# A change to a kernel

A Trainium2 kernel in raw Bass. Each change is traced through the code before it is run; then its result is given, and at the end why.

## The inputs

From the reference program:

~~~python
kernel_name = 'mk_vit_tower_d2_tok_img1024_r4_1f72a9'
~~~

The reference program's inputs, by name, type and shape:

~~~text
x: float32 [64, 3, 168, 168]
L0_tok_pixel_masks: float32 [4, 1, 168, 168]
L0_tok_conv_w: float32 [256, 3, 14, 14]
L0_tok_class_emb: float32 [256]
L0_tok_la_ln_q_g: float32 [256]
L0_tok_la_ln_q_b: float32 [256]
L0_tok_la_wq: float32 [256, 256]
L0_tok_la_ln_kv_g: float32 [256]
L0_tok_la_ln_kv_b: float32 [256]
L0_tok_la_wkv: float32 [256, 512]
L0_tok_la_proj_w: float32 [256, 256]
L0_tok_la_proj_b: float32 [256]
L0_tok_ga_ln_q_g: float32 [256]
L0_tok_ga_ln_q_b: float32 [256]
L0_tok_ga_wq: float32 [256, 256]
L0_tok_ga_ln_kv_g: float32 [256]
L0_tok_ga_ln_kv_b: float32 [256]
L0_tok_ga_wkv: float32 [256, 512]
L0_tok_ga_proj_w: float32 [256, 256]
L0_tok_ga_proj_b: float32 [256]
L0_tok_mod_w: float32 [256, 256]
L0_tok_mod_b: float32 [256]
L0_attn_W_Iq: float32 [128, 256]
L0_attn_W_Ik: float32 [128, 256]
L0_attn_W_Iw: float32 [4, 256]
L0_attn_gate_bias: float32 [4]
L0_attn_head_importance_bias: float32 [16]
L0_attn_W_q: float32 [256, 256]
L0_attn_W_k: float32 [256, 256]
L0_attn_W_v: float32 [256, 256]
L0_attn_W_gv: float32 [256, 256]
L0_attn_W_go: float32 [256, 256]
L0_attn_W_o: float32 [256, 256]
L0_ffn_g1: float32 [256]
L0_ffn_g2: float32 [256]
L0_ffn_Wq: float32 [256, 256]
L0_ffn_Wkc: float32 [64, 256]
L0_ffn_Wvc: float32 [64, 256]
L0_ffn_Wo: float32 [256, 256]
L0_ffn_Wr: float32 [8, 256]
L0_ffn_expert_bias: float32 [8]
L0_ffn_sW1: float32 [256, 256]
L0_ffn_sW2: float32 [256, 256]
L0_ffn_sW3: float32 [256, 256]
L0_ffn_eW1: float32 [8, 256, 256]
L0_ffn_eW2: float32 [8, 256, 256]
L0_ffn_eW3: float32 [8, 256, 256]
L1_attn_W_Q: float32 [8, 256, 32]
L1_attn_W_K: float32 [8, 256, 32]
L1_attn_W_V: float32 [8, 256, 32]
L1_attn_W_G: float32 [256, 256]
L1_attn_W_O: float32 [256, 256]
L1_attn_gn_weight: float32 [256]
L1_attn_gn_bias: float32 [256]
L1_ffn_W1: float32 [1024, 256]
L1_ffn_b1: float32 [1024]
L1_ffn_W2: float32 [256, 1024]
L1_ffn_b2: float32 [256]
~~~

## The kernel

This version passes the check below. Parts that the changes do not touch are left out, as marked.

~~~python
from contextlib import ExitStack
import numpy as np
import concourse.bass as bass
from concourse import mybir
F32 = mybir.dt.float32
ALU = mybir.AluOpType
ACT = mybir.ActivationFunctionType
AX = mybir.AxisListType
P = 128
B = 64
HB = B // 2
T = 17
# ... lines 13 to 16 left out
NJ = 9
ITERS = 8
XC = NJ * P
# ... lines 20 to 22 left out
NT = B * T
NH = HB * T
NWH = HB * HW
CH = NH // 2
LC = NWH // 2
QC = C // 4
FIXED = T * 256 + T * T * 4 + NJ * C + 2 * T * 16
# ... lines 30 to 33 left out
EPS_LN = 1e-5
# ... lines 35 to 49 left out
def build(nc, a, out):
    ctx = ExitStack()
    with ctx:
# ... lines 53 to 55 left out
        def sem(name):
            if name not in sems:
                sems[name] = ctx.enter_context(nc.semaphore(name))
            return sems[name]
        ps = ctx.enter_context(nc.psum_tensor("ps", [P, 8, 512], F32))
        hT, xT, yT, oT = (sb(n, [P, 2, NT]) for n in ("hT", "xT", "yT", "oT"))
# ... lines 62 to 90 left out
        prodW = take(NJ * C)
# ... lines 92 to 100 left out
        kv_flat = take(NJ * 2 * KVS)
        kv_raw = kv_flat.rearrange("p (j s n) -> p j s n", j=NJ, s=2)
# ... lines 103 to 114 left out
        sc = take(NJ * 8)
# ... lines 116 to 168 left out
        NORMS = [("lnga", 0), ("ln0", 0), ("lnga", 1), ("ln0", 1), ("ln1", 0), ("rms1", 0), ("rms2", 0),
                 ("ln2", 0), ("ln1", 1), ("rms1", 1), ("rms2", 1), ("ln2", 1), ("ln3", 0), ("ln3", 1)]
        NORM_BANKS = {"lnga": X4, "ln0": X4, "ln1": Y4, "rms1": Y4, "rms2": Y4, "ln2": X4, "ln3": X4}
# ... lines 172 to 179 left out
        def _(sp):
# ... lines 181 to 206 left out
            for g in range(XRING, ITERS * NCG):
                sp.wait_ge(sem("conv_evac"), 2 * (g - XRING) + 2)
                load_x(g)
            sp.wait_ge(sem("win_done"), ITERS)
# ... lines 211 to 226 left out
            for s in range(2):
                for c in range(2):
                    sp.wait_ge(sem("final"), 4 * s + 2 * c + 2)
                    load(out[:, :, cols(s, c)], hT[:, :, cols(s, c)], "out_done")
            sp.wait_ge(sem("out_done"), 64)
        @block.tensor
        def _(pe):
# ... lines 234 to 255 left out
            def conv(i, beside=None):
                for g in range(2 * NCG):
                    c, m = g // 2, g % 2
                    r = (NCG * i + c) % XRING
                    if m == 0:
                        pe.wait_ge(sem(f"x_in{r}"), 32 * ((NCG * i + c) // XRING + 1))
                    after(pe, "conv_evac", 6 * i + g - 1)
                    for kk in range(4):
                        mm(ps[:, g % 2, 0:CONV_N], w_conv[:, kk, m * P:(m + 1) * P],
                           x_main[r][:, kk, :], start=(kk == 0), stop=False)
                    mm(ps[:, g % 2, 0:CONV_N], w_convr[0:K_REST, m * P:(m + 1) * P],
                       x_rest[r][0:K_REST, :], start=False, stop=True).then_inc(sem("conv_ready"), 1)
                    if beside and g in beside:
                        beside[g]()
            def window_kv(i, drained=()):
                waits(drained)
                for j in range(NJ):
                    if j % 3 == 0:
                        pe.wait_ge(sem("conv_evac"), 6 * i + 2 * (j // 3) + 2)
                    b = 2 + 2 * (j % 2)
                    after(pe, "kv_evac", 9 * i + j - 1)
                    for s in range(2):
                        for kk in range(2):
                            last = mm(ps[:, b + s, 0:KVN], patch_emb[:, kk, j * P:(j + 1) * P],
                                      w_kvc[:, kk, s, 0:KVN], start=(kk == 0), stop=(kk == 1))
                    last.then_inc(sem("kv_ready"), 1)
                pe.wait_ge(sem("sums_ready"), i + 1)
                after(pe, "win_done", i - 1)
                st = ps[:, 6 + i % 2, :]
                for j in range(NJ):
                    mm(st[:, 300 + j:301 + j], sq_sum[:, j * P:(j + 1) * P], avg[:, 0:1], start=True, stop=True)
                mm(st[:, 309:310], rsq_sum, avg[:, 0:1], start=True, stop=True)
                for kk in range(2):
# ... lines 289 to 295 stand in the diff
                        for m in range(2):
                            last = nc.tensor.transpose(ps[:, X4[g], (2 * i + m) * P:(2 * i + m + 1) * P],
                                                       aggW[:, 2 * g + i, m * P:(m + 1) * P], ident[:, :])
                    last.then_inc(sem("aggT_ready"), 1)
            def linear(name, s, w, src, n, banks, src_ready, drained=(), used=None):
                waits(drained)
                for c in range(2):
                    waits(src_ready(c))
                    for m in range(2):
                        for k in range(2):
                            last = mm(ps[:, banks[2 * c + m], 0:n], w[:, k, m * P:(m + 1) * P],
                                      src[:, k, cols(s, c, n)], start=(k == 0), stop=(k == 1))
                        last.then_inc(sem(name + "_ready"), 1)
            def norm_stats(name, s, src, n, src_ready, drained=()):
                banks = NORM_BANKS[name]
                waits(drained)
                for c in range(2):
                    waits(src_ready(c))
                    if not name.startswith("rms"):
                        for k in range(2):
                            mm(ps[:, banks[2 * c], 0:n], avg[:, :], src[:, k, cols(s, c, n)],
                               start=(k == 0), stop=(k == 1))
                    after(pe, *norm(name, s, "sq", c + 1))
                    for k in range(2):
                        last = mm(ps[:, banks[2 * c + 1], 0:n], avg[:, :], sqb[:, spot(name, s, c) % 2, k, 0:n],
                                  start=(k == 0), stop=(k == 1))
                    last.then_inc(sem("norm_stat"), 1)
            def to_images(name, s, w, src, n, nt, banks, src_ready, drained=()):
                groups = (nt + 1) // 2
                waits(drained)
# ... lines 326 to 333 left out
                                          src[:, k, s * NH + t * HB:s * NH + (t + 1) * HB], w[:, k, q, :],
                                          start=(k == 0), stop=(k == 1), skip_group_check=True)
                    last.then_inc(sem(name + "_ready"), 1)
            spread = ident[:, :].rearrange("p (m r b) -> p r m b", m=2, r=2)
            def to_channels(name, s, src, nt, banks, ready, drained=()):
                waits(drained)
                pe.wait_ge(sem(ready), s + 1)
                for g in range((nt + 7) // 8):
                    for t in range(8 * g, min(8 * g + 8, nt)):
                        for r in range(2):
                            last = mm(ps[64 * r:64 * r + 64, banks[g], (t % 8) * QC:(t % 8 + 1) * QC]
                                      .rearrange("p (m b) -> p m b", m=2),
                                      src[:, t, 0:QC], spread[:, r], start=True, stop=True, skip_group_check=True)
                    last.then_inc(sem(name + "_ready"), 1)
            def token_ready(name, s, n=CH):
                return lambda t: [norm(name, s, "out", min(2, ((t + 1) * HB - 1) // n + 1))]
            def local_output(s):
                agg_transposes(s)
                linear("proj", s, w_proj, xT, LC, X4, lambda c: [("aggT_used", 2 * s + c + 1)],
                       [("w_tok_in", 80), ("aggT_used", 2 * s + 2)])
            def patch_output(s):
# ... lines 355 to 361 stand in the diff
                    last = mm(ps[:, 2, 0:2], avg[:, :], small[:, 2 * k:2 * k + 2], start=(k == 0), stop=(k == 1))
                last.then_inc(sem("cls_stat"), 1)
            def class_query():
                pe.wait_ge(sem("cls_bcast"), 1)
                pe.wait_ge(sem("w_tok_in"), 80)
                for q in range(4):
                    for k in range(2):
                        last = mm(ps[32 * q:32 * q + 32, 3, 0:QC], small[:, 16 + 64 * k:16 + 64 * k + 32],
                                  w_gq[:, k, q, :], start=(k == 0), stop=(k == 1))
                last.then_inc(sem("gq_ready"), 1)
            def global_kv(s):
                to_images("gkv", s, w_gkv, xT, 128, HW, X4, lambda t: [("lnga_aff", 2 * s + t // 8 + 1)],
                          [norm("lnga", s, "out", 2)])
            def class_output(s):
                to_channels("gagg", s, small[:, 272:336].unsqueeze(1), 1, X4, "gatt_done", [("gkv_used", 8 * s + 8), ("kv_evac", NJ * 6)])
                pe.wait_ge(sem("gagg_used"), s + 1)
                for m in range(2):
                    for k in range(2):
                        last = mm(ps[:, 3 + m, 0:HB], w_gproj[:, k, m * P:(m + 1) * P],
                                  oT[:, k, s * NH:s * NH + HB], start=(k == 0), stop=(k == 1))
                    last.then_inc(sem("gproj_ready"), 1)
            def ln0_stats(s):
                norm_stats("ln0", s, hT, CH, lambda c: [], [("h_tok", 4 * s + 4), ("h_cls", 2 * s + 2)])
            def att0_qkv(s):
                to_images("qkv0", s, w_qkvg, xT, 256, T, X4, token_ready("ln0", s),
                          [("w_attn_in", 48), norm("ln0", s, "out", 2)])
            def att0_gate(s):
                linear("go", s, w_go, xT, CH, X4, lambda c: [], [("qkv0_used", 9 * s + 9)])
            def of_tokens(ap, i):
                return ap.rearrange("p (t b) -> p b t", b=HB)[:, i, :]
            def att0_channels(s):
                to_channels("att0", s, qkv(s, 256), T, Y4, "att0_done", [("win_done", ITERS), ("moe_used", 4 * s)])
            def att0_output(s):
                linear("wo", s, w_o, oT, CH, Y4, lambda c: [("att0_gated", 2 * s + c + 1)], [("att0_used", 3 * s + 3)])
                norm_stats("ln1", s, hT, CH, lambda c: [("wo_used", 4 * s + 2 * c + 2)], [("wo_used", 4 * s + 4)])
            def mqa_scores(s):
                t_ = mqa_of[s]
                linear("mq", s, w_mq, yT, CH, Y4, lambda c: [norm("rms1", s, "out", c + 1)],
                       [norm("ln1", s, "out", 2), ("w_ffn_in", 48)])
                pe.wait_ge(sem("mq_used"), 4 * s + 3)
                for c in range(2):
                    for k in range(2):
                        last = mm(ps[:, Y4[c], 0:CH], w_mk[:, k, :], yT[:, k, cols(s, c)],
                                  start=(k == 0), stop=(k == 1))
                    last.then_inc(sem("mk_ready"), 1)
                for g in range(8):
                    for k in range(2):
                        for j in range(4):
                            last = mm(ps[32 * j:32 * j + T, Y4[2], g * QC:(g + 1) * QC],
                                      of_tokens(yT[:, k, s * NH:(s + 1) * NH], 4 * g + j), w_mv[:, k, :],
# ... lines 412 to 443 left out
            def att1_output(s):
                linear("mo", s, w_mo, oT, CH, Y4, lambda c: [("att1_used", 4 * s + 4)])
                norm_stats("rms2", s, xT, CH, lambda c: [("mo_used", 4 * s + 2 * c + 2)], [("mo_used", 4 * s + 4)])
            def router(s):
                after(pe, *norm("rms2", s, "out", 2))
                for t in range(5):
                    n = min(P, NH - t * P)
                    for k in range(2):
                        c0 = s * NH + t * P
                        last = mm(ps[0:n, Y4[0], t * NEXP:(t + 1) * NEXP], yT[:, k, c0:c0 + n], w_r[:, k, :],
# ... lines 454 to 467 left out
            def experts(s, c, drained=()):
                base = 36 * s + 18 * c
                waits(drained)
                after(pe, "moe_used", 4 * s + 2 * c)
                for n in range(18 + 2):
                    if n < 18:
# ... lines 474 to 476 left out
                        for w in range(2):
                            for k in range(2):
                                last = mm(ps[:, 2 + 2 * (n % 2) + w, 0:CH], w_exp[:, e, w, k, m * P:(m + 1) * P],
                                          yT[:, k, cols(s, c)], start=(k == 0), stop=(k == 1))
# ... lines 481 to 492 left out
            def retention_stats(s):
                norm_stats("ln2", s, hT, CH, lambda c: [("moe_used", 4 * s + 2 * c + 2)])
            def retention_qkv(s):
                to_images("qkv2", s, w_l1qkv, xT, 192, T, X4, token_ready("ln2", s),
                          [("w_l1_in", 128), norm("ln2", s, "out", 2)])
            def retention_gate(s):
                linear("g", s, w_l1g, xT, CH, X4, lambda c: [], [("qkv2_used", 9 * s + 9)])
# ... lines 500 to 505 left out
                linear("l1o", s, w_l1o, oT, CH, Y4, lambda c: [("att2_gated", 2 * s + c + 1)],
                       [("att2_used", 3 * s + 3), ("gam_used", 1)])
            def mlp(s):
                pe.wait_ge(sem("tern_done"), 1)
                norm_stats("ln3", s, hT, CH, lambda c: [("l1o_used", 4 * s + 2 * c + 2)],
                           [("qkv2_used", 18), ("g_used", 8), ("l1o_used", 4 * s + 4)])
                after(pe, *norm("ln3", s, "out", 2))
                for c in range(2):
                    k0 = 2 * s + c
                    for f in range(8):
                        after(pe, "hid_done", 8 * k0 + f - 3)
                        for k in range(2):
                            last = mm(ps[:, Y4[f % 4], 0:CH], w_t1[:, k, f * P:(f + 1) * P],
                                      xT[:, k, cols(s, c)], start=(k == 0), stop=(k == 1))
                        last.then_inc(sem("fc1_ready"), 1)
                    pe.wait_ge(sem("hid_done"), 8 * k0 + 8)
                    for m in range(2):
                        for f in range(8):
                            last = mm(ps[:, X4[2 * c + m], 0:CH], w_t2[:, f, m * P:(m + 1) * P],
                                      hid[:, c, f, :], start=(f == 0), stop=(f == 7))
                        last.then_inc(sem("fc2_ready"), 1)
            pe.wait_ge(sem("w_conv_in"), 32)
# ... lines 528 to 541 stand in the diff
            window_kv(7)
            local_output(1)
            patch_output(1)
            lnga_stats(1)
            global_kv(1)
            att0_channels(0)
            class_output(1)
            ln0_stats(1)
            att0_output(0)
            att0_qkv(1)
            mqa_scores(0)
            att0_gate(1)
            mqa_weigh(0)
            att1_output(0)
            router(0)
            combine(0)
            experts(0, 0)
            experts(0, 1)
            att0_channels(1)
            retention_stats(0)
            att0_output(1)
            retention_qkv(0)
# ... lines 564 to 570 left out
            experts(1, 1)
            att2_channels(0)
            retention_stats(1)
            att2_output(0)
            retention_qkv(1)
            retention_gate(1)
            mlp(0)
            att2_channels(1)
            att2_output(1)
            mlp(1)
        @block.scalar
        def _(act):
            A = nc.scalar.activation
            def waits(pairs):
                for s, value in pairs:
                    after(act, s, value)
            def window_rstd(i):
                act.wait_ge(sem("var10"), i + 1)
                A(st10, st10, ACT.Ln).then_inc(sem("ln10"), 1)
                act.wait_ge(sem("ln10"), i + 1)
                A(st10, st10, ACT.Exp, scale=-0.5).then_inc(sem("rstd10"), 1)
# ... lines 592 to 598 stand in the diff
                    act.wait_ge(sem("conv_ready"), 6 * i + g + 1)
                    if g == 0:
# ... lines 601 to 612 stand in the diff
                    act.wait_ge(sem("kv_ready"), 9 * i + j + 1)
                    b = 2 + 2 * (j % 2)
                    A(kv_raw[:, j, :, 0:KVN], ps[:, b:b + 2, 0:KVN], ACT.Copy).then_inc(sem("kv_evac"), 1)
                    if beside and j in beside:
                        beside[j]()
            def norm_act(name, s, src, n, src_ready, drained=()):
                banks = NORM_BANKS[name]
                waits(drained)
                for c in range(2) if name != "rms1" else ():
                    waits(src_ready(c))
                    after(act, "norm_stat", norm(name, s, "stat", c + 1)[1] - 2)
                    A(sqb[:, spot(name, s, c) % 2, :, 0:n], src[:, :, cols(s, c, n)],
                      ACT.Square).then_inc(sem("norm_sq"), 1)
                if not name.startswith("rms"):
                    for c in range(2):
                        after(act, *norm(name, s, "stat", c + 1))
                        after(act, "norm_out", spot(name, s, c) - 1)
                        A(lnv[:, spot(name, s, c) % 2, 0:n], ps[:, banks[2 * c], 0:n],
                          ACT.Square).then_inc(sem("norm_mu2"), 1)
                for c in range(2):
                    r = lnv[:, spot(name, s, c) % 2, 0:n]
# ... lines 634 to 646 left out
                    else:
                        last = A(to, src, ACT.Copy)
                    last.then_inc(sem(name + "_used"), 1)
            def channels_evac(name, s, banks):
                for g in range(3):
                    n = min(8, T - 8 * g)
                    act.wait_ge(sem(name + "_ready"), 3 * s + g + 1)
                    c0 = s * NH + 8 * g * HB
                    A(oT[:, :, c0:c0 + n * HB].rearrange("p m (t b) -> p m t b", t=n),
                      ps[:, banks[g], 0:n * QC].rearrange("p (t m b) -> p m t b", t=n, m=2),
                      ACT.Copy).then_inc(sem(name + "_used"), 1)
            def local_output(s):
                for g in range(2):
                    act.wait_ge(sem("aggT_ready"), 2 * s + g + 1)
                    c0 = s * NH + 2 * g * P
                    A(xT[:, :, c0:c0 + 2 * P].rearrange("p m (i n) -> p m i n", i=2),
                      ps[:, X4[g], :].rearrange("p (i m n) -> p m i n", i=2, m=2),
                      ACT.Copy).then_inc(sem("aggT_used"), 1)
            def patch_output(s):
                for c in range(2):
                    for m in range(2):
# ... lines 668 to 673 stand in the diff
                    for m in range(2):
                        y = xT[:, m, cols(s, c, LC)]
                        last = A(y, y, ACT.Identity, bias=v("ga_ln_kv_b", m), scale=v("ga_ln_kv_g", m))
                    last.then_inc(sem("lnga_aff"), 1)
            def class_norm():
                act.wait_ge(sem("cls_var"), 1)
                A(small[:, 8:9], small[:, 8:9], ACT.Ln).then_inc(sem("cls_ln"), 1)
                act.wait_ge(sem("cls_ln"), 1)
                A(small[:, 8:9], small[:, 8:9], ACT.Exp, scale=-0.5).then_inc(sem("cls_rstd"), 1)
            def global_kv(s):
                if s == 1:
                    act.wait_ge(sem("win_done"), ITERS)
                images_evac("gkv", s, qkv(s, 128), 128, HW, X4)
            def ga_exp(s):
                act.wait_ge(sem("gsc_max"), s + 1)
                A(gs, gs, ACT.Exp, scale=C ** -0.5).then_inc(sem("gsc_exp"), 1)
            def class_output(s):
                act.wait_ge(sem("gagg_ready"), s + 1)
                A(oT[:, :, s * NH:s * NH + HB], ps[:, 2, 0:QC].rearrange("p (m b) -> p m b", m=2),
                  ACT.Copy).then_inc(sem("gagg_used"), 1)
            def ln0(s):
                norm_act("ln0", s, hT, CH, lambda c: [("h_tok", 4 * s + 4), ("h_cls", 2 * s + 2)])
            def att0_qkv(s):
                act.wait_ge(sem("gatt_done"), s + 1)
                images_evac("qkv0", s, qkv(s, 256), 256, T, X4, gate=True)
            def att0_gate(s):
                for c in range(2):
                    for m in range(2):
                        act.wait_ge(sem("go_ready"), 4 * s + 2 * c + m + 1)
                        A(yT[:, m, cols(s, c)], ps[:, X4[2 * c + m], 0:CH], ACT.Sigmoid).then_inc(sem("go_used"), 1)
# ... lines 704 to 708 left out
            def att0_output(s):
                norm_act("ln1", s, hT, CH, lambda c: [("wo_used", 4 * s + 2 * c + 2)])
                norm_act("rms1", s, xT, CH, lambda c: [])
# ... lines 712 to 723 left out
            def mqa_exp(s):
                t_ = mqa_of[s]
                act.wait_ge(sem("att1_max"), s + 1)
                A(t_.p3[:, :, 0:T], t_.p3[:, :, 0:T], ACT.Exp, scale=QC ** -0.5).then_inc(sem("att1_exp"), 1)
# ... lines 728 to 739 left out
            def att1_output(s):
                norm_act("rms2", s, xT, CH, lambda c: [("mo_used", 4 * s + 2 * c + 2)])
# ... lines 742 to 758 left out
            def retention_stats(s):
                norm_act("ln2", s, hT, CH, lambda c: [("moe_used", 4 * s + 2 * c + 2)])
            def retention_qkv(s):
                images_evac("qkv2", s, qkv(s, 192), 192, T, X4)
            def retention_gate(s):
                for c in range(2):
                    for m in range(2):
                        act.wait_ge(sem("g_ready"), 4 * s + 2 * c + m + 1)
                        A(yT[:, m, cols(s, c)], ps[:, X4[2 * c + m], 0:CH], ACT.Silu).then_inc(sem("g_used"), 1)
            def group_norm(s):
                act.wait_ge(sem("gn_var"), s + 1)
                A(S[:, 0:34], S[:, 0:34], ACT.Ln).then_inc(sem("gn_ln"), 1)
                act.wait_ge(sem("gn_ln"), s + 1)
                A(S[:, 0:34], S[:, 0:34], ACT.Exp, scale=-0.5).then_inc(sem("gn_rstd"), 1)
            def mlp(s):
                norm_act("ln3", s, hT, CH, lambda c: [("l1o_used", 4 * s + 2 * c + 2)])
                for c in range(2):
                    k0 = 2 * s + c
                    for f in range(8):
                        act.wait_ge(sem("fc1_ready"), 8 * k0 + f + 1)
                        if f == 0:
                            after(act, "fc2_ready", 2 * k0 - 2)
                        A(hid[:, c, f, :], ps[:, Y4[f % 4], 0:CH], ACT.Relu,
                          bias=v("b1", f)).then_inc(sem("hid_done"), 1)
            def ln_exp_table():
                nc.scalar.preload_act_table_set("natural_log_exp_and_others")
            ln_exp_table()
# ... lines 786 to 799 stand in the diff
            conv_evac(7)
            kv_evac(7)
            att_exp("att0", 0, 4, 16 ** -0.5)
            window_rstd(7)
# ... lines 804 to 809 stand in the diff
            class_output(1)
            ln0(1)
# ... lines 812 to 820 stand in the diff
            combine(0)
            experts(0, 0, 8, lambda: att_exp("att0", 1, 4, 16 ** -0.5))
            experts(0, 1)
            ln_exp_table()
            att0_channels(1)
            retention_stats(0)
            att0_output(1)
            retention_qkv(0)
            mqa_scores(1)
            mqa_exp(1)
            mqa_weigh(1)
            retention_gate(0)
            ln_exp_table()
            att1_output(1)
            router(1)
            combine(1)
            experts(1, 0)
            experts(1, 1, 7, lambda: group_norm(0))
            ln_exp_table()
            channels_evac("att2", 0, Y4)
            retention_stats(1)
            retention_qkv(1)
            retention_gate(1)
            ln_exp_table()
# ... lines 845 to 849 left out
        def _(dve):
# ... lines 851 to 889 left out
            sc3 = sc.rearrange("p (j h) -> p j h", j=NJ)
            def window_sums(i):
                s, r = i // 4, i % 4
                dve.wait_ge(sem("conv_evac"), 6 * i + 6)
                after(dve, "stat_ready", i)
                link(V.tensor_reduce(red_sq, patch_emb.rearrange("p m (j n) -> p m n j", j=NJ), AX.X, ALU.add))
                link(V.tensor_scalar(red, red_sq, 1.0 / NJ, None, ALU.mult))
                V.tensor_copy(yT[:, :, s * NH + r * P:s * NH + (r + 1) * P], red)
# ... lines 898 to 900 left out
            def window_scores(i):
                dve.wait_ge(sem("stat_ready"), i + 1)
                dve.wait_ge(sem("kv_evac"), 9 * i + 9)
                st = ps[:, 6 + i % 2, :]
                V.tensor_copy(mean10[:, 0:NJ], kv_raw[:, :, 0, C])
                link(V.tensor_copy(mean10[:, NJ:NJ + 1], st[:, C:C + 1]))
                link(V.tensor_tensor(mean10, mean10, mean10, ALU.mult))
                link(V.tensor_tensor(st10, st[:, 300:310], mean10, ALU.subtract))
                V.tensor_scalar(st10, st10, 0.0, EPS_LN, ALU.max, ALU.add).then_inc(sem("var10"), 1)
                dve.wait_ge(sem("rstd10"), i + 1)
                link(V.scalar_tensor_tensor(out=q_win, in0=st[:, 0:C], scalar=st10[:, NJ:NJ + 1],
                                            in1=bias_row[:, 2 * C:3 * C], op0=ALU.mult, op1=ALU.add))
                prod3 = prodW.rearrange("p (j n) -> p j n", j=NJ)
                V.tensor_tensor(qk_tmp, q_win, bias_row[:, 0:C], ALU.mult)
                link(V.tensor_tensor(prod3, kv_raw[:, :, 0, 0:C],
                                     q_win.unsqueeze(1).to_broadcast([P, NJ, C]), ALU.mult))
                V.tensor_reduce(qb8, qk_tmp.rearrange("p (h d) -> p h d", h=8), AX.X, ALU.add)
                link(V.tensor_reduce(sc, prodW.rearrange("p (a d) -> p a d", d=32), AX.X, ALU.add))
                r9 = st10[:, 0:NJ].unsqueeze(2).to_broadcast([P, NJ, 8])
                link(V.tensor_tensor(sc3, sc3, r9, ALU.mult))
                link(V.tensor_tensor(sc3, sc3, qb8.unsqueeze(1).to_broadcast([P, NJ, 8]), ALU.add))
                link(V.tensor_reduce(sm8, sc.rearrange("p (j h) -> p h j", j=NJ), AX.X, ALU.max))
                V.tensor_tensor(sc3, sc3, sm8.unsqueeze(1).to_broadcast([P, NJ, 8]),
                                ALU.subtract).then_inc(sem("sc_max"), 1)
# ... lines 925 to 931 stand in the diff
                link(V.tensor_tensor(sc3, sc3, qb8.unsqueeze(1).to_broadcast([P, NJ, 8]), ALU.mult))
                link(V.tensor_tensor(sc3, sc3, r9, ALU.mult))
                link(V.tensor_tensor(prodW.rearrange("p (j h d) -> p j h d", j=NJ, h=8),
                                     kv_raw[:, :, 1, 0:C].rearrange("p j (h d) -> p j h d", h=8),
                                     sc3.unsqueeze(3).to_broadcast([P, NJ, 8, 32]), ALU.mult))
                link(V.tensor_reduce(qk_tmp, prodW.rearrange("p (j n) -> p n j", j=NJ), AX.X, ALU.add))
                V.tensor_tensor(aggW[:, i % 4, :], qk_tmp, bias_row[:, C:2 * C], ALU.add).then_inc(sem("win_done"), 1)
                dve.wait_ge(sem("win_done"), i + 1)
            def norm_dve(name, s, src, dst, n, eps, gain=None, drained=()):
                banks = NORM_BANKS[name]
                centred = not name.startswith("rms")
                waits(drained)
                x = []
                for c in range(2):
                    r = lnv[:, spot(name, s, c) % 2, 0:n]
                    cc = cols(s, c, n)
                    if name != "rms1":
                        after(dve, *norm(name, s, "stat", c + 1))
                    if name == "rms1":
                        after(dve, "norm_out", spot(name, s, c) - 1)
                        link(V.tensor_tensor(r, r, r, ALU.mult))
                        link(V.tensor_tensor(r, r, sqb[:, c, 0, 0:n], ALU.mult))
                        V.tensor_scalar(r, r, eps, None, ALU.add).then_inc(sem("norm_var"), 1)
                    elif centred:
                        after(dve, *norm(name, s, "mu2", c + 1))
                        link(V.tensor_tensor(r, ps[:, banks[2 * c + 1], 0:n], r, ALU.subtract))
                        if name == "ln1":
                            V.tensor_scalar(sqb[:, c, 0, 0:n], r, 0.0, None, ALU.max)
                        V.tensor_scalar(r, r, 0.0, eps, ALU.max, ALU.add).then_inc(sem("norm_var"), 1)
                        x.append(mark(V.tensor_tensor(
                            dst[:, :, cc], src[:, :, cc],
                            ps[:, banks[2 * c], 0:n].unsqueeze(1).to_broadcast([P, 2, n]), ALU.subtract)))
                    else:
                        after(dve, "norm_out", spot(name, s, c) - 1)
                        V.tensor_scalar(r, ps[:, banks[2 * c + 1], 0:n], eps, None,
                                        ALU.add).then_inc(sem("norm_var"), 1)
                for c in range(2):
                    r = lnv[:, spot(name, s, c) % 2, 0:n]
                    cc = cols(s, c, n)
                    after(dve, *norm(name, s, "rstd", c + 1))
                    if centred:
                        need(x[c])
                        last = V.tensor_tensor(dst[:, :, cc], dst[:, :, cc],
                                               r.unsqueeze(1).to_broadcast([P, 2, n]), ALU.mult)
                    else:
                        for m in range(2):
                            last = V.scalar_tensor_tensor(out=dst[:, m, cc], in0=src[:, m, cc], scalar=v(gain, m),
                                                          in1=r, op0=ALU.mult, op1=ALU.mult)
                    last.then_inc(sem("norm_out"), 1)
            gq = small[:, 144:144 + QC]
            def class_query():
# ... lines 983 to 991 left out
                V.tensor_scalar(small[:, 8:9], small[:, 8:9], 0.0, EPS_LN, ALU.max, ALU.add).then_inc(sem("cls_var"), 1)
# ... lines 993 to 1008 left out
            def local_out(s):
                for c in range(2):
                    for m in range(2):
                        dve.wait_ge(sem("proj_ready"), 4 * s + 2 * c + m + 1)
                        y = yT[:, m, cols(s, c, LC)]
                        V.scalar_tensor_tensor(out=y, in0=ps[:, X4[2 * c + m], 0:LC], scalar=v("la_proj_b", m),
                                               in1=y, op0=ALU.add, op1=ALU.add).then_inc(sem("local_out"), 1)
# ... lines 1016 to 1036 left out
            def class_token(s):
                for m in range(2):
                    dve.wait_ge(sem("gproj_ready"), 2 * s + m + 1)
                    V.tensor_scalar(hT[:, m, s * NH + NWH:(s + 1) * NH], ps[:, 3 + m, 0:HB], small[:, 4 + m:5 + m],
                                    None, ALU.add).then_inc(sem("h_cls"), 1)
# ... lines 1042 to 1155 left out
            def att0_gated(s):
                for c in range(2):
                    dve.wait_ge(sem("att0_used"), 3 * s + min(3, ((c + 1) * CH - 1) // 256 + 1))
                    dve.wait_ge(sem("go_used"), 4 * s + 4)
                    V.tensor_tensor(oT[:, :, cols(s, c)], oT[:, :, cols(s, c)], yT[:, :, cols(s, c)],
                                    ALU.mult).then_inc(sem("att0_gated"), 1)
            def add_to_h(name, s, banks):
                for c in range(2):
                    for m in range(2):
                        y = hT[:, m, cols(s, c)]
                        dve.wait_ge(sem(name + "_ready"), 4 * s + 2 * c + m + 1)
                        V.tensor_tensor(y, y, ps[:, banks[2 * c + m], 0:CH], ALU.add).then_inc(sem(name + "_used"), 1)
            def att0_output(s):
                add_to_h("wo", s, Y4)
                norm_dve("ln1", s, hT, xT, CH, EPS_LN)
                for c in range(2):
                    after(dve, *norm("ln1", s, "out", c + 1))
                    link(V.tensor_tensor(hT[:, :, cols(s, c)], hT[:, :, cols(s, c)], xT[:, :, cols(s, c)], ALU.add))
                norm_dve("rms1", s, xT, yT, CH, EPS_RMS, gain="g1")
            def att1_output(s):
                for c in range(2):
                    for m in range(2):
                        pb = ps[:, Y4[2 * c + m], 0:CH]
                        dve.wait_ge(sem("mo_ready"), 4 * s + 2 * c + m + 1)
                        V.tensor_tensor(hT[:, m, cols(s, c)], hT[:, m, cols(s, c)], pb, ALU.add)
                        V.tensor_tensor(xT[:, m, cols(s, c)], xT[:, m, cols(s, c)], pb,
                                        ALU.add).then_inc(sem("mo_used"), 1)
                norm_dve("rms2", s, xT, yT, CH, EPS_RMS, gain="g2")
# ... lines 1184 to 1221 left out
            def experts(s, c, between):
# ... lines 1223 to 1236 left out
                for m in range(2):
                    y = hT[:, m, cols(s, c)]
                    V.tensor_tensor(y, y, ps[:, m, 0:CH], ALU.add).then_inc(sem("moe_used"), 1)
            def att2_norm(s):
# ... lines 1241 to 1252 left out
                V.tensor_scalar(S[:, 0:34], S[:, 0:34], 1.0 / 32, EPS_LN, ALU.mult, ALU.add).then_inc(sem("gn_var"), 1)
# ... lines 1254 to 1257 left out
            def att2_gated(s):
                for c in range(2):
# ... lines 1260 to 1265 left out
                    V.tensor_tensor(oT[:, :, cols(s, c)], oT[:, :, cols(s, c)], yT[:, :, cols(s, c)],
# ... lines 1267 to 1270 left out
                                apply_absolute_value=True).then_inc(sem("gam_sum"), 1)
            def ternary_thresholds():
                dve.wait_ge(sem("gam_ready"), 1)
                V.tensor_scalar(gam[:, 2:4], ps[:, Y4[3], 0:2], 1.0 / 1024, EPS_LN, ALU.mult,
                                ALU.add).then_inc(sem("gam_used"), 1)
                dve.wait_ge(sem("gam_used"), 1)
                link(V.tensor_scalar(gam[:, 4:6], gam[:, 2:4], 0.5, None, ALU.mult))
                link(V.tensor_scalar(gam[:, 6:8], gam[:, 2:4], -0.5, None, ALU.mult))
            def ternary_weights():
                for w in range(2):
                    raw, t_ = exp_flat[:, 2048 * w:2048 * (w + 1)], tern[:, 2048 * w:2048 * (w + 1)]
                    link(V.tensor_scalar(t_, raw, gam[:, 6 + w:7 + w], None, ALU.is_lt))
                    last = V.scalar_tensor_tensor(out=t_, in0=raw, scalar=gam[:, 4 + w:5 + w], in1=t_,
                                                  op0=ALU.is_gt, op1=ALU.subtract)
                last.then_inc(sem("tern_done"), 1)
            def final(s, c, m):
                y = hT[:, m, cols(s, c)]
                dve.wait_ge(sem("fc2_ready"), 4 * s + 2 * c + m + 1)
                V.scalar_tensor_tensor(out=y, in0=ps[:, X4[2 * c + m], 0:CH], scalar=v("b2", m), in1=y,
                                       op0=ALU.add, op1=ALU.add).then_inc(sem("final"), 1)
            class_query()
            for i in range(4):
# ... lines 1293 to 1309 stand in the diff
            window_scores(6)
            run(att, CUT_SCORES[1] - CUT_SCORES[0])
            window_output(6)
            window_sums(7)
            run(att)
            softmax_shift("att0", 4)
            window_scores(7)
            window_output(7)
            local_out(1)
            softmax_scale("att0", 0, 4)
            run(att_w, CUT_WEIGH[0])
            norm_dve("lnga", 1, yT, xT, LC, EPS_LN, drained=[("proj_ready", 8)])
            run(att_w)
            done("att0", 0)
            global_attention(1)
            att0_gated(0)
            class_token(1)
            norm_dve("ln0", 1, hT, xT, CH, EPS_LN, drained=[("gkv_ready", 16)])
            att0_output(0)
            att, att_w = att0_scores(1), att0_weigh(1)
            run(att, 2)
# ... lines 1331 to 1348 left out
            norm_dve("ln2", 0, hT, xT, CH, EPS_LN)
# ... lines 1350 to 1375 left out
            norm_dve("ln2", 1, hT, xT, CH, EPS_LN)
# ... lines 1377 to 1380 left out
            norm_dve("ln3", 0, hT, xT, CH, EPS_LN)
# ... lines 1382 to 1392 left out
            norm_dve("ln3", 1, hT, xT, CH, EPS_LN)
# ... lines 1394 to 1427 left out
def lay_out(i):
# ... lines 1429 to 1434 left out
    x = x.reshape(ITERS, PATCH_K, NCG, CONV_N).transpose(0, 2, 1, 3).reshape(ITERS * NCG, PATCH_K, CONV_N)
    wc = t("conv_w").reshape(C, PATCH_K).T
    a = {
        "x_main": x[:, 0:512].reshape(ITERS * NCG, 4, P, CONV_N).transpose(0, 2, 1, 3),
# ... lines 1439 to 1476 left out
~~~

## The check

Each version is built for the chip and then run in the instruction-level simulator with its race detector on. The run must end, and the outputs must be finite and agree with the reference within bounds. A version can fail by a data race, a semaphore race, a deadlock, NaN or inf, wrong values, a read of memory that it has not written, or a refusal by the build. The simulator fills memory that was never written with NaN and refuses most reads of bytes that still belong to an earlier tile.

## Change 1, to the kernel above

~~~diff
--- before.py
+++ after.py
@@ -289,7 +289,7 @@
                     last = mm(st[:, 0:KVN], red[:, kk, :], w_lqc[:, kk, 0:KVN], start=(kk == 0), stop=(kk == 1))
                 last.then_inc(sem("stat_ready"), 1)
             def agg_transposes(s):
-                pe.wait_ge(sem("kv_evac"), NJ * (5 if s == 0 else ITERS))
+                pe.wait_ge(sem("kv_evac"), NJ * 4 * (s + 1))
                 for g in range(2):
                     pe.wait_ge(sem("win_done"), 4 * s + 2 * g + 2)
                     for i in range(2):
@@ -355,7 +355,7 @@
                 linear("mod", s, w_mod, yT, LC, X4, lambda c: [("local_out", 4 * s + 2 * c + 2)],
                        [("local_out", 4 * s + 4)])
             def lnga_stats(s):
-                norm_stats("lnga", s, yT, LC, lambda c: [], [("h_tok", 4 * s + 4)])
+                norm_stats("lnga", s, yT, LC, lambda c: [], [("h_tok", 4 * s + 4), ("kv_evac", NJ * (5 + 3 * s))])
             def class_stats():
                 pe.wait_ge(sem("cls_cols"), 1)
                 for k in range(2):
@@ -528,14 +528,17 @@
             pe.wait_ge(sem("bank_filled"), 1)
             conv(0, {0: weight_means, 1: kv_bias, 2: q_bias, 3: class_stats, 5: class_query})
             window_kv(0, [("w_kv_ready", 1), ("gq_used", 1)])
-            for i in range(1, 5):
+            for i in range(1, 4):
                 conv(i)
                 window_kv(i)
-            conv(5, {0: lambda: local_output(0), 2: lambda: patch_output(0), 3: lambda: lnga_stats(0)})
+            conv(4)
+            local_output(0)
+            patch_output(0)
+            window_kv(4, [("h_tok", 4)])
+            conv(5, {1: lambda: lnga_stats(0)})
             global_kv(0)
             window_kv(5, [("gkv_used", 8)])
-            conv(6, {0: lambda: class_output(0), 3: lambda: ln0_stats(0)})
-            att0_qkv(0)
+            conv(6, {0: lambda: class_output(0), 1: lambda: ln0_stats(0), 4: lambda: att0_qkv(0)})
             att0_gate(0)
             window_kv(6, [("go_used", 4)])
             conv(7)
@@ -592,7 +595,7 @@
             def window_exp(i):
                 act.wait_ge(sem("sc_max"), i + 1)
                 A(sc, sc, ACT.Exp, scale=C ** -0.5).then_inc(sem("sc_exp"), 1)
-            def conv_evac(i, beside=None):
+            def conv_evac(i, beside=None, rstd_at=0, exp_at=2):
                 for g in range(2 * NCG):
                     c, m = g // 2, g % 2
                     pc = slice(c * CONV_N, (c + 1) * CONV_N)
@@ -601,12 +604,12 @@
                         after(act, "sums_ready", i)
                     A(patch_emb[:, m, pc], ps[:, g % 2, 0:CONV_N], ACT.Copy)
                     A(patch_sq[:, m, pc], ps[:, g % 2, 0:CONV_N], ACT.Square).then_inc(sem("conv_evac"), 1)
-                    if g == 0 and i > 0:
-                        window_rstd(i - 1)
-                    if g == 2 and i > 0:
-                        window_exp(i - 1)
                     if beside and g in beside:
                         beside[g]()
+                    if g == rstd_at and i > 0:
+                        window_rstd(i - 1)
+                    if g == exp_at and i > 0:
+                        window_exp(i - 1)
             def kv_evac(i, beside=None):
                 after(act, "win_done", i)
                 for j in range(NJ):
@@ -668,6 +671,7 @@
                         act.wait_ge(sem("mod_ready"), 4 * s + 2 * c + m + 1)
                         A(hT[:, m, cols(s, c, LC)], ps[:, X4[2 * c + m], 0:LC], ACT.Identity,
                           bias=v("mod_b", m)).then_inc(sem("h_tok"), 1)
+            def lnga(s):
                 norm_act("lnga", s, yT, LC, lambda c: [("local_out", 4 * s + 2 * c + 2)])
                 for c in range(2):
                     after(act, *norm("lnga", s, "out", c + 1))
@@ -786,14 +790,17 @@
             act.wait_ge(sem("w_first_in"), 64)
             conv_evac(0, {4: class_norm})
             kv_evac(0)
-            for i in range(1, 5):
+            for i in range(1, 4):
                 conv_evac(i)
                 kv_evac(i)
-            conv_evac(5, {0: lambda: local_output(0), 3: lambda: patch_output(0)})
+            conv_evac(4)
+            local_output(0)
+            patch_output(0)
+            kv_evac(4)
+            conv_evac(5, {2: lambda: lnga(0)}, exp_at=3)
             global_kv(0)
             kv_evac(5, {4: lambda: ga_exp(0)})
-            conv_evac(6, {0: lambda: class_output(0), 3: lambda: ln0(0)})
-            att0_qkv(0)
+            conv_evac(6, {0: lambda: class_output(0), 1: lambda: ln0(0), 4: lambda: att0_qkv(0)}, 1, 3)
             att0_gate(0)
             ln_exp_table()
             kv_evac(6)
@@ -804,6 +811,7 @@
             window_exp(7)
             local_output(1)
             patch_output(1)
+            lnga(1)
             global_kv(1)
             att0_channels(0)
             ga_exp(1)
@@ -812,9 +820,10 @@
             att0_output(0)
             att0_qkv(1)
             mqa_scores(0)
+            ln_exp_table()
+            mqa_exp(0)
             att0_gate(1)
             ln_exp_table()
-            mqa_exp(0)
             mqa_weigh(0)
             att1_output(0)
             router(0)
@@ -925,7 +934,7 @@
             def window_output(i):
                 r9 = st10[:, 0:NJ].unsqueeze(2).to_broadcast([P, NJ, 8])
                 dve.wait_ge(sem("sc_exp"), i + 1)
-                if i >= 4:
+                if i == 4:
                     dve.wait_ge(sem("aggT_ready"), 2)
                 link(V.tensor_reduce(sm8, sc.rearrange("p (j h) -> p h j", j=NJ), AX.X, ALU.add))
                 link(V.reciprocal(qb8, sm8))
@@ -1293,17 +1302,17 @@
                 window_sums(i)
                 window_scores(i)
                 window_output(i)
+            local_out(0)
             window_sums(4)
             window_scores(4)
-            local_out(0)
+            norm_dve("lnga", 0, yT, xT, LC, EPS_LN, drained=[("proj_ready", 4)])
             window_output(4)
-            norm_dve("lnga", 0, yT, xT, LC, EPS_LN, drained=[("proj_ready", 4)])
             window_sums(5)
             global_attention(0)
+            class_token(0)
+            norm_dve("ln0", 0, hT, xT, CH, EPS_LN, drained=[("gkv_ready", 8)])
             window_scores(5)
-            class_token(0)
             window_output(5)
-            norm_dve("ln0", 0, hT, xT, CH, EPS_LN, drained=[("gkv_ready", 8)])
             window_sums(6)
             att, att_w = att0_scores(0), att0_weigh(0)
             run(att, 2 + CUT_SCORES[0])
~~~

### Trace

1. The hunks in diff order.
- `agg_transposes`: the `kv_evac` threshold goes from 45/72 to 36/72 for s=0/1. It touches X4 banks and `aggW`.
- PE `lnga_stats`: gains a drain `("kv_evac", NJ * (5 + 3 * s))`, which is 45 or 72.
- PE main order: `local_output(0)` and `patch_output(0)` move between `conv(4)` and `window_kv(4)`. `window_kv(4)` gains `("h_tok", 4)`. `lnga_stats(0)` goes beside `conv(5)` at g=1. In `conv(6)`, `ln0_stats(0)` is at g=1 and `att0_qkv(0)` at g=4.
- ACT `conv_evac`: `rstd_at` and `exp_at` become parameters, and the `beside` call now precedes both.
- ACT `patch_output`: its norm tail becomes `lnga(s)`.
- ACT main order: `local_output(0)` and `patch_output(0)` follow `conv_evac(4)`. `lnga(0)` is beside `conv_evac(5)` at g=2 with `exp_at=3`. `conv_evac(6)` has entries 0, 1 and 4.
- ACT: `lnga(1)` is called explicitly, and `mqa_exp(0)` moves before `att0_gate(1)`.
- DVE `window_output`: `if i >= 4` becomes `if i == 4`.
- DVE main order: `local_out(0)`, `norm_dve("lnga", 0)`, `class_token(0)` and `norm_dve("ln0", 0)` move earlier.

2. `agg_transposes(0)` and the KV banks. Can transposes overwrite KV results not yet drained? `window_kv(i)` writes banks `2 + 2 * (j % 2)` and the next, so 2 to 5. When PE reaches `local_output(0)`, only windows 0 to 3 have been issued, which is 36 increments of `kv_evac`. The threshold is `NJ * 4 * (0 + 1)` = 36. For s=1 it is 72 after eight windows. Both match what has been issued. The old value 45 would now block, because `window_kv(4)` comes later. This closes on the count.

3. First half of the move: does the chain around window 4 advance? PE runs `conv(4)`, and ACT runs `conv_evac(4)` with `window_rstd(3)` at g=0 and `window_exp(3)` at g=2. DVE meanwhile is in `window_scores(3)`, needing `stat_ready` 4 and `kv_evac` 36, both supplied by `window_kv(3)` and `kv_evac(3)`. DVE then does `window_output(3)`, giving `win_done` 4. PE transposes wait `win_done` 2 and 4, giving `aggT_ready` 1 and 2. ACT `local_output(0)` raises `aggT_used` to 2, and PE runs proj. DVE is at `local_out(0)`, directly after the window loop, and raises `local_out` to 4. PE runs mod and ACT raises `h_tok` to 4. No circle appears here.

4. Bank reuse by `window_kv(4, [("h_tok", 4)])`. The last X4 user before it is mod, drained by four ACT reads that each increment `h_tok`. The value 4 covers all four. ACT then runs `kv_evac(4)`, whose `win_done` threshold 4 is met. DVE `window_sums(4)` needs `conv_evac` 30, complete after `conv_evac(4)`, so `sums_ready` 5 and then `stat_ready` 5 follow. `window_kv(4)` ends.

5. PE and ACT in window 5, by hand. PE `conv(5, {1: lnga_stats})` does:
- g=0: waits `conv_evac` 29, already 30; then `conv_ready` becomes 31.
- g=1: waits `conv_evac` 30, met; `conv_ready` becomes 32.
- Then, by `if beside and g in beside: beside[g]()`, `lnga_stats(0)` is issued on PE before any g=2 matmul.

ACT `conv_evac(5, {2: lnga}, exp_at=3)` does:
- g=0: waits `conv_ready` 31, evacuates, then `window_rstd(4)` waits `var10` 5, which DVE `window_scores(4)` supplies.
- g=1: waits `conv_ready` 32, evacuates.
- g=2: `act.wait_ge(sem("conv_ready"), 6 * i + g + 1)` asks for 33.

6. What does PE need inside `lnga_stats(0)`? `norm_stats` drains `h_tok` 4 and `kv_evac` 45, both met. For c=0 it issues the mean matmuls into `banks[0]`, then `after(pe, *norm(name, s, "sq", c + 1))`. The suspicion: is that wait met by an ACT instruction issued before ACT stops at 33?

The only printed increment of `norm_sq` is in `norm_act`, `ACT.Square).then_inc(sem("norm_sq"), 1)`. `("lnga", 0)` is the first entry of `NORMS`, so no earlier norm has run that could have raised the count. The squares for this norm come from ACT's `lnga(0)`, now called only through the `beside` entry at g=2. That entry is executed after the g=2 evacuation, hence after `conv_ready` 33.

7. The circle. PE waits for the first `norm_sq` of lnga before it can issue conv g=2. ACT waits for `conv_ready` 33, raised only by conv g=2, before it can issue that Square. Could either engine step around it? The Trainium skill's tensor engine page says only LDWEIGHTS may be pulled ahead of in-flight MATMULs, while matmuls keep program order. Its queue section calls ScalarE strict FIFO. The conv g=2 matmul sits behind the second-half lnga statistics matmul in PE program order, so neither engine can pass its wait.

8. Could another engine feed either semaphore? `conv_ready` is incremented only in PE `conv`. DVE by then has finished `window_scores(4)` up to its last lines at most: `rstd10` 5 arrived at ACT g=0, so it raises `sc_max` to 5 and enters `norm_dve("lnga", 0)`. There it waits for the `stat` threshold, which PE cannot raise. The definitions of `norm` and `after` are among the lines left out, but their use as a stage semaphore with a count for c+1 is shown by every pairing in `norm_stats`, `norm_act` and `norm_dve`. The version before paired both sides at g=3, where PE issues conv g=3 first and ACT's g=3 wait is therefore met. The new pair is 1 on PE against 2 on ACT, one position apart in the bad direction.

9. The same test for `conv(6)`. PE has 0, 1, 4 and ACT has 0, 1, 4. At g=1 PE has issued `conv_ready` 38 before `ln0_stats(0)`, and ACT's g=1 wait is exactly 38, so ACT reaches `ln0(0)`. `window_rstd(5)` follows at g=1, after the norm, and DVE places `norm_dve("ln0", 0)` before `window_scores(5)`. `att0_qkv` is at 4 on both. DVE needs `sc_exp` 6 for `window_output(5)`; ACT gives it at g=3. This pairing closes.

10. `window_output` with `i == 4`. The wait on `aggT_ready` 2 protects `aggW[:, 0:4]` before windows 4 to 7 rewrite it. DVE executes windows 5 to 7 after window 4 in its own queue and the semaphore never falls in printed lines, so one wait covers the rest.

11. Remaining places. `lnga(1)` follows `patch_output(1)` directly, giving the old order for s=1. PE's 72 threshold there equals eight windows. `mqa_exp(0)` before `att0_gate(1)` needs `att1_max` 1. Its DVE producer order lies in omitted lines, so that move is undecided, but it comes later than window 5.

12. Weighing. Bank and buffer ordering through window 4 holds. The first thing met is the circle at window 5: PE `lnga_stats(0)` after conv g=1 against ACT `lnga(0)` after evacuation g=2. It depends on no timing and occurs on every schedule. The forecast is a deadlock.

Verdict before the run: it deadlocks (chance of passing: 3 in 100).

### Result

The version deadlocked.

~~~text
DeadlockException: Deadlock detected!
simulate(): machine quiescent with 41 timeline(s) still parked — deadlock:
  core 0 I-127: parked on SemWait { wait: SyncWait { sync_type: semaphore, id: 109, ant_name: Some("conv_evac"), wait_mode: sem_ge_imm, wait_value: Some(34), wait_reg: None }, receive_overhead_ns: 0 }
  core 0 I-4056: parked on SemWait { wait: SyncWait { sync_type: semaphore, id: 121, ant_name: Some("conv_ready"), wait_mode: sem_ge_imm, wait_value: Some(33), wait_reg: None }, receive_overhead_ns: 8 }
  core 0 I-5323: parked on SemWait { wait: SyncWait { sync_type: semaphore, id: 144, ant_name: Some("norm_stat"), wait_mode: sem_ge_imm, wait_value: Some(1), wait_reg: None }, receive_overhead_ns: 11 }
[cut]
~~~

## Trying a fix

Steps 5 to 7 found this circle: I-4056 is the wait for `conv_ready` 33 at ACT g=2, and I-5323 is a wait for `norm_stat` 1, which `lnga_stats(0)` cannot raise. Moving that entry to g=2 on PE supplies 33 and keeps ACT's chosen order.

~~~diff
--- before.py
+++ after.py
@@ -536,5 +536,5 @@
             patch_output(0)
             window_kv(4, [("h_tok", 4)])
-            conv(5, {1: lambda: lnga_stats(0)})
+            conv(5, {2: lambda: lnga_stats(0)})
             global_kv(0)
             window_kv(5, [("gkv_used", 8)])
~~~

PE now issues conv g=2 first. It needs about `conv_evac` 31, which ACT raises at g=0, and it brings `conv_ready` to 33. ACT then reaches `lnga(0)` and the squares; `var10` 5 was already served at g=0, and `sc_exp` 5 follows at g=3. The pairing in `conv(6)` already matches. What remains is a fault hidden behind the circle, chiefly the move of `mqa_exp(0)`, whose DVE producer is left out, or an overlap of buffers. Chance of passing: 85 in 100.

The patched version passed the check.

The pass confirms that one group later on PE breaks the circle in the simulator; the patched version was not run on a chip. The patch cures the fault and adds no wait. It gives up only PE's slot g=1: the lnga statistics now follow conv group 2. Moving ACT's `lnga(0)` from g=2 to g=1 is another place that the code shows; no run tested it. That `conv_evac` 31 is the wait before group 2 rests on the left-out `after`, as "about" allows.

## Why change 1 failed

The rule is that work slotted between groups may wait only for what the other engine can reach with the groups already issued. It comes from the code's semaphores and from the Trainium skill's tensor engine page: matmuls keep program order, and ScalarE is strict FIFO. Before the change both sides stood at g=3, so PE had issued the group that ACT waited for. A chip would hang as well (not run).

The trace in hindsight. Steps 5 to 8 decided it, and they hold. Step 8's meaning of `norm` and `after` rested on left-out lines; the parked `norm_stat` wait agrees with lnga being the first norm. The patched version's pass settles, for the simulator, the doubt in step 11 about `mqa_exp(0)`. It also agrees with steps 2 to 4, 9 and 10, whose lines stay unchanged, though no run tested those hunks alone.

To carry over. When work is slotted between numbered groups of two engines' loops, compare the slot on each side: an engine that waits inside its slot for the other's work must first have issued every group the other needs to reach that work.
